# A change to a kernel

A Trainium2 kernel in raw Bass. Each change is traced through the code before it is run; then its result is given, and at the end why.

## The inputs

From the reference program:

~~~python
kernel_name = 'mk_seq_preln_d2_jaxref_r8_b7c2e4'
~~~

The reference program's inputs, by name, type and shape:

~~~text
L0_attn_x: float32 [8, 1024, 128]
L0_attn_Wq: float32 [256, 128]
L0_attn_Wkv_down: float32 [64, 128]
L0_attn_Wk_up: float32 [256, 64]
L0_attn_Wv_up: float32 [256, 64]
L0_attn_Wo: float32 [128, 256]
L0_ffn_gate_w: float32 [14, 128]
L0_ffn_w1: float32 [14, 128, 256]
L0_ffn_b1: float32 [14, 256]
L0_ffn_w2: float32 [14, 256, 128]
L0_ffn_b2: float32 [14, 128]
L1_attn_Wq: float32 [128, 128]
L1_attn_Wk: float32 [128, 128]
L1_attn_Wv: float32 [128, 128]
L1_attn_Wo: float32 [128, 128]
L1_ffn_router_w: float32 [8, 128]
L1_ffn_W1: float32 [8, 128, 512]
L1_ffn_b1: float32 [8, 512]
L1_ffn_W2: float32 [8, 512, 128]
L1_ffn_b2: float32 [8, 128]
~~~

## The kernel

This version passes the check below. Parts that the changes do not touch are left out, as marked.

~~~python
from contextlib import ExitStack
import concourse.bass as bass
from concourse import mybir
F32 = mybir.dt.float32
BF16 = mybir.dt.bfloat16
F16 = mybir.dt.float16
I32 = mybir.dt.int32
U32 = mybir.dt.uint32
ALU = mybir.AluOpType
ACT = mybir.ActivationFunctionType
AX = mybir.AxisListType
P = 128
B, T, D = 8, 1024, 128
NTOK = B * T
TILES = NTOK // P
G = 4
GT = G * P
GROUPS = TILES // G
H0, DH0, LR = 8, 32, 64
HW0 = H0 * DH0
UNITS = B * H0
KT = T // P
# ... lines 23 to 28 left out
E0, F0 = 14, 256
E1, F1 = 8, 512
BT = 256
REGION = NTOK + BT
# ... lines 33 to 76 left out
def project(nc, c, X, x_in, w, q2, k2, v0, ESCALE):
    with ExitStack() as ctx:
        def sb(name, shape, dt=F32):
            return ctx.enter_context(nc.sbuf_tensor(name, shape, dt))
# ... lines 81 to 92 left out
        p_xT = ctx.enter_context(nc.psum_tensor("pj_pxT", [P, GT], F32))
        p_lat = ctx.enter_context(nc.psum_tensor("pj_plat", [P, GT], F32))
        p_qk = ctx.enter_context(nc.psum_tensor("pj_pqk", [P, 4, GT], F32))
        p_v = ctx.enter_context(nc.psum_tensor("pj_pv", [P, G, HW0], F32))
# ... lines 97 to 105 left out
        def after(g, n=1):
# ... lines 107 to 111 left out
        def from_first(eng, sem, value):
            if not (isinstance(value, int) and value <= 0):
                eng.wait_ge(sem, value)
# ... lines 115 to 155 left out
        def _(pe):
            def turn(g):
# ... lines 158 to 160 left out
                for t in range(G):
                    mm = nc.tensor.transpose(p_xT[:, t * P:(t + 1) * P], xn[:, t, :], c["ident"][:, :])
                mm.then_inc(pxT_d, 1)
            def iteration(g):
                n = number(g)
                if exists(g):
# ... lines 167 to 170 left out
                    for cc in range(2):
                        mm = nc.tensor.matmul(p_qk[:, cc, :], wq[:, cc * P:(cc + 1) * P], xT[:, :], start=True, stop=True)
# ... lines 173 to 175 left out
                    for cc in range(2):
                        mm = nc.tensor.matmul(p_qk[:, 2 + cc, :], wku[:, cc * P:(cc + 1) * P], lat[:, :], start=True, stop=True)
# ... lines 178 to 180 left out
                if exists(g):
                    from_first(pe, v_d, n)
                    for t in range(G):
                        mm = nc.tensor.matmul(p_v[:, t, :], lat[:, t * P:(t + 1) * P], wvu[:, :], start=True, stop=True)
# ... lines 185 to 188 left out
            nc.tensor.matmul(norms[:, 0:HW0 + LR], c["ones"][:, :], squares[:, 0:HW0 + LR], start=True, stop=True)
            nc.tensor.matmul(norms[:, 512:512 + HW0], c["ones"][0:LR, :], squares[0:LR, HW0 + LR:2 * HW0 + LR],
                             start=True, stop=True).then_inc(norms_d, 1)
# ... lines 192 to 196 left out
        def _(act):
# ... lines 198 to 202 left out
            def normalise(g):
# ... lines 204 to 206 left out
                for t in range(G):
                    last = nc.scalar.activation(xn[:, t, :], x_of(g)[:, t, :], ACT.Identity,
# ... lines 209 to 231 left out
        def _(dve):
            def moments(g):
                n = number(g)
                apart(dve, x_arrived[g[1]], (g[0] + 1) * 16, passed)
                for t in range(G):
                    last = nc.vector.bn_stats(stats[:, t, :], x_of(g)[:, t, :])
                last.then_inc(stats_d, 1)
                apart(dve, stats_d, 2 * n + 1, passed)
                for t in range(G):
                    last = nc.vector.bn_aggr(mv[:, t, :], stats[:, t, :])
# ... lines 242 to 265 left out
            def bounds():
# ... lines 267 to 269 left out
                nc.vector.tensor_reduce(bound[:, 1:2], norms[:, 512:512 + HW0], AX.X, ALU.max).then_inc(bounds_d, 1)
                nc.vector.tensor_reduce(bound[:, 2:3], norms[:, HW0:HW0 + LR], AX.X, ALU.add).then_inc(bounds_d, 1)
# ... lines 272 to 277 left out
                def step(ins):
                    n[0] += 1
                    ins.then_inc(bounds_d, 1)
                    dve.wait_ge(bounds_d, n[0])
# ... lines 282 to 290 left out
            def iteration(g):
# ... lines 292 to 298 left out
                if exists(g):
# ... lines 300 to 303 left out
                    nc.vector.tensor_copy(vs[:, :, half * G:(half + 1) * G, :].rearrange("p h k d -> p k h d"),
                                          p_v[:, :, :].rearrange("p k (h d) -> p k h d", h=H0)).then_inc(v_d, 1)
# ... lines 306 to 314 left out
RING = SCORES + 1
SCORE_BANKS = tuple(i % 3 for i in range(SLOTS * SCORES - 4)) + (0, 1, 0, 2)
MAX_BANKS = tuple(i % 2 for i in range(SLOTS * RING))
POOL_SUMS = (1, 2, 3, 4)
def last_use(banks, i):
    return next(d for d in range(1, len(banks)) if banks[i - d] == banks[i])
def attend(nc, c, X, GATE, SLOT, tabs, q2, k2, v0, o0, inv0, xs, xn0, W0, w, ESCALE):
    with ExitStack() as ctx:
        def sb(name, shape, dt=F32):
            return ctx.enter_context(nc.sbuf_tensor(name, shape, dt))
        sem = semaphores(ctx, nc, "at", True)
        KA, KB = 3 * DH0, 3 * DH0 + 2
        Q = T // 4
# ... lines 328 to 340 left out
        p_o = [ctx.enter_context(nc.psum_tensor(f"p_o{i}", [P, 2, Q], F32)) for i in range(2)]
# ... lines 342 to 346 left out
        (ones_d, max_scores, max_read, max_row, max_T, max_parts, max_hi_d, max_in, scores,
         probs_d, pv_d, sum_p_d, den_d, od_d, inv_d, o_d, passed) = (
            sem(f"{n}") for n in ("ones", "max_scores", "max_read", "max_row", "max_T",
                                     "max_parts", "max_hi_d", "max_in", "scores", "probs", "pv",
                                     "sum_p", "den", "od", "inv", "o", "passed"))
        ST, NX, FIRST = KT, 3, 12
        wo, wg, oT = sb("r_wo", [P, 2, D]), sb("r_wg", [P, E0]), [sb(f"r_oT{i}", [P, 2, GT]) for i in range(2)]
        xn = [[sb(f"r_xn{i}{j}", [P, G, D]) for j in range(2)] for i in range(NX)]
# ... lines 355 to 377 stand in the diff
        rows_out = [sem(f"rows_out{i}") for i in range(NX)]
        kept = [sem(f"kept{i}") for i in range(NX)]
        PV0, O0, OD0, INV0, DEN0, SP0, ONE = SLOTS * KT, SLOTS, 2, 2, 3, len(POOL_SUMS) + 1, 1
        LOADS, LAST = 5, UNITS - 1
        block = ctx.enter_context(nc.Block())
        def from_first(eng, sem, value):
            if value > 0:
                eng.wait_ge(sem, value)
        def group_of(T_, g):
            return T_[:, g * GT:(g + 1) * GT].rearrange("p (t d) -> p t d", t=G)
        def sequence(gap, piece):
            b, rest = divmod(gap - FIRST - piece, H0)
            return b if rest == 0 and 0 <= b < B else None
        @block.sync
        def _(sp):
            def load(u):
# ... lines 394 to 398 left out
                sp.dma_start(qa[s][0:2 * DH0, :], parts(q2, slice(0, 1)).broadcast_to([DH0, 2, T])).then_inc(operands_in[s], 16)
# ... lines 400 to 422 left out
            def spread_inverses(u):
                apart(sp, inv_stored, ONE + (u + 1) * 16, passed)
                apart(sp, o_d, O0 + u - 1, passed)
                sp.dma_start(inv[u % 2][:, :], inv0[u:u + 1].rearrange("o (j q) -> (o j) q", j=4).unsqueeze(1)
                             .broadcast_to([4, DH0, Q])).then_inc(inv_in[u % 2], 16)
# ... lines 428 to 436 left out
            def keep_rows(b):
                apart(sp, xn_d, 2 * b + 2, passed)
                for i in range(2):
                    sp.dma_start(xn0[:, (2 * b + i) * GT:(2 * b + i + 1) * GT],
                                 xn[b % NX][i][:, :, :].rearrange("p t d -> p (t d)")).then_inc(kept[b % NX], 16)
# ... lines 442 to 453 left out
            sp.dma_start(W0[:, :, W:W + D], w["b2"].unsqueeze(0).broadcast_to([P, E0, D])).then_inc(weights_in, 16)
            load(SLOTS)
            sp.wait_ge(zeros_d, 1)
# ... lines 457 to 481 left out
            sp.wait_ge(tabs_d, 1 + TAIL_STEPS)
            zero_tails(sp, xs, lambda e: zeros[:, :, :], tabs, range(0, E0 // 2), E0, tails_out[0])
            sp.wait_ge(weights_in, (E0 + 4) * 16)
            sp.wait_ge(surplus_out, surplus_of(2, E0) * 16)
            for i in range(NX):
                sp.wait_ge(kept[i], len(range(i, B, NX)) * 32)
            sp.wait_ge(tails_out[0], E0 // 2 * 16)
        @block.gpsimd
        def _(pool):
            def normalise(u):
                pool.wait_ge(inv_in[u % 2], ONE + (u // 2 + 1) * 16)
# ... lines 493 to 503 stand in the diff
            def head(u):
                i = u % 2
                pool.wait_ge(den_d, DEN0 + u - 1)
# ... lines 507 to 519 left out
            nc.gpsimd.memset(zeros[:, :, :], 0.0).then_inc(zeros_d, 1)
            pool.wait_ge(zeros_d, 1)
            pool.sem_inc(sum_p_d, SP0)
            pool.sem_inc(o_d, O0)
            for u in range(UNITS):
# ... lines 525 to 531 stand in the diff
                pool.wait_ge(rows_out[i], len(range(i, B, NX)) * ST * 2 * 16)
        def max_place(s, n):
            return s * RING + (n if n < TURN else n + 1)
        def max_bank(s, n):
# ... lines 536 to 543 left out
        def _(pe):
            def max_bank_read(u, place):
                at = place % RING - last_use(MAX_BANKS, place)
                ago, at = (1, at + RING) if at < 0 else (0, at)
# ... lines 548 to 550 left out
                elif u >= ago:
                    pe.wait_ge(max_read, (u - ago) * SCORES + (at if at < TURN else at - 1) + 1)
            def max_half(u, n):
# ... lines 554 to 557 left out
                for j in range(4):
                    mm = nc.tensor.matmul(max_bank(s, n)[j * DH0:(j + 1) * DH0, :],
# ... lines 560 to 562 left out
                mm.then_inc(max_scores, 1)
# ... lines 564 to 568 left out
                nc.tensor.matmul(turn_bank(s)[0:KT, 0:P], rowmax[:, :], c["ident"][:, :], start=True, stop=True,
                                 tile_position=(0, 0)).then_inc(max_T, 1)
            def score(u, k, h):
# ... lines 572 to 578 left out
                for j in range(4):
                    cols = slice(k * P + j * DH0, k * P + (j + 1) * DH0)
                    mm = nc.tensor.matmul(score_bank(s, k, h)[j * DH0:(j + 1) * DH0, :], ka[s][:, cols], qa[s][:, q],
                                          start=True, stop=True, tile_position=(0, j * DH0))
                mm.then_inc(scores, 1)
            def spread(u, col, lhs, rhs, start, stop):
                for j in range(4):
                    mm = nc.tensor.matmul(p_o[u % 2][j * DH0:(j + 1) * DH0, col, :], lhs, rhs[:, j * Q:(j + 1) * Q],
# ... lines 587 to 593 left out
            def denominators(u):
                pe.wait_ge(sum_p_d, SP0 + (u + 1) * len(POOL_SUMS))
                spread(u, 1, c["ones"][:, 0:DH0], sum_p[u % 2], False, False)
                for k in range(len(POOL_SUMS) + 1, KT):
                    last = spread(u, 1, c["ones"][:, 0:DH0], probs[k], False, k == KT - 1)
                last.then_inc(den_d, 1)
            def key_tile(u, k):
                nxt = (u, k + 2) if k + 2 < KT else (u + 1, k + 2 - KT)
                for h in range(2):
                    if nxt[0] < UNITS:
                        score(*nxt, h)
                    if u + 2 < UNITS:
                        max_half(u + 2, 2 * k + h)
                values(u, k)
            def attention(b, i):
                pe.wait_ge(oT_in[i], (b + 1) * 32)
                if i:
                    pe.wait_ge(x_d, 2 * b + 1)
                else:
# ... lines 613 to 618 stand in the diff
                                              start=(cc == 0), stop=(cc == 1))
                mm.then_inc(y_d, 1)
            def turn(b, i):
                pe.wait_ge(xn_d, 2 * b + i + 1)
                if i:
                    pe.wait_ge(shift_d, 2 * b + 1)
# ... lines 625 to 630 stand in the diff
            def logits(b, i):
                pe.wait_ge(xT_d, 2 * b + i + 1)
                for t in range(G):
                    mm = nc.tensor.matmul(gate_ps[:, t, :], xT[:, t * P:(t + 1) * P], wg[:, :], start=True, stop=True)
                mm.then_inc(gate_d, 1)
            def ranks(b):
                pe.wait_ge(shift_d, 2 * b + 2)
# ... lines 638 to 646 stand in the diff
                    logits(b, 0)
                b = sequence(gap, 6)
                if b is not None:
                    logits(b, 1)
            def behind(gap):
                b = sequence(gap, 0)
                if b == 0:
                    pe.wait_ge(weights_in, (E0 + 4) * 16)
                if b is not None:
                    attention(b, 0)
                b = sequence(gap, 1)
                if b is not None:
                    attention(b, 1)
                b = sequence(gap, 4)
                if b is not None:
                    turn(b, 0)
# ... lines 663 to 669 stand in the diff
            pe.sem_inc(den_d, DEN0)
            pe.wait_ge(ones_d, SLOTS)
            for n in range(SCORES):
                max_half(0, n)
# ... lines 674 to 694 left out
            turn(B - 2, 0)
            logits(B - 2, 0)
            turn(B - 2, 1)
            logits(B - 2, 1)
            ranks(B - 2)
            for i in range(2):
                attention(B - 1, i)
            for i in range(2):
# ... lines 703 to 711 stand in the diff
                act.wait_ge(den_d, DEN0 + u + 1)
                act.wait_ge(o_d, O0 + u - SLOTS + 1)
                nc.scalar.copy(od[u % SLOTS][:, :, :], p_o[u % 2][:, :, :]).then_inc(od_d, 1)
# ... lines 715 to 717 left out
            def normalise(b, i, t):
                if t == 0:
                    act.wait_ge(rstd_d, 2 * b + 2)
                    from_first(act, rows_out[b % NX], b // NX * ST * 2 * 16)
                    from_first(act, kept[b % NX], b // NX * 32)
                ins = nc.scalar.activation(xn[b % NX][i][:, t, :], group_of(X, 2 * b + i)[:, t, :], ACT.Identity,
# ... lines 724 to 726 left out
            def copy_turned(b, i):
                act.wait_ge(pxT_d, 2 * b + i + 1)
                nc.scalar.copy(xT[:, :], p_r[:, :]).then_inc(xT_d, 1)
# ... lines 730 to 735 stand in the diff
                    if b is not None:
                        normalise(b, 0, k - 4)
                else:
                    b = sequence(h, 5)
                    if b is not None:
                        normalise(b, 1, k)
                if k == 6:
                    for i in range(2):
                        b = sequence(h, 5 + i)
                        if b is not None:
                            copy_turned(b, i)
# ... lines 747 to 752 stand in the diff
                    if k == 4:
                        b = sequence(u, 4)
                        if b is not None:
# ... lines 756 to 762 left out
                        act.wait_ge(sum_p_d, SP0 + (u - 1) * len(POOL_SUMS) + 1 + (POOL_SUMS.index(k) if k else 0))
                    for h in range(2):
                        act.wait_ge(scores, u * SCORES + 2 * k + h + 1)
                        nc.scalar.activation(probs[k][:, h * HALF:(h + 1) * HALF], score_bank(u % SLOTS, k, h)[:, :], ACT.Exp,
                                             scale=ESCALE[:, 0:1]).then_inc(probs_d, 1)
                    behind_tile(u, k)
            for b in range(B - 2, B):
                roots(b)
                for i in range(2):
                    for t in range(G):
                        normalise(b, i, t)
# ... lines 774 to 779 stand in the diff
        @block.vector
        def _(dve):
            def half_max(u, n):
                dve.wait_ge(max_scores, u * SCORES + n + 1)
                nc.vector.reduce_max(halfmax[u % 2][:, n // 2, n % 2:n % 2 + 1], max_bank(u % SLOTS, n)[:, :], AX.X).then_inc(max_read, 1)
            def row_maxima(u):
                dve.wait_ge(max_read, (u + 1) * SCORES)
                nc.vector.reduce_max(rowmax[:, :], halfmax[u % 2][:, :, :], AX.X).then_inc(max_row, 1)
            def split_maxima(u):
# ... lines 789 to 793 left out
                nc.vector.scalar_tensor_tensor(out=max_lo[:, :], in0=turned, scalar=-1.0 / MAX_UNIT,
                                               in1=max_hi[:, :], op0=ALU.mult, op1=ALU.subtract).then_inc(max_parts, 1)
            def invert(u):
                dve.wait_ge(few_in, ONE + (u + 1) * 16)
                nc.vector.reciprocal(few[u % 2][:, :], few[u % 2][:, :]).then_inc(inv_d, 1)
            def add_attention(b, i):
                g = 2 * b + i
                dve.wait_ge(y_d, g + 1)
                nc.vector.tensor_tensor(group_of(X, g), group_of(X, g), y_ps, ALU.add).then_inc(x_d, 1)
                dve.wait_ge(x_d, g + 1)
                for t in range(G):
                    last = nc.vector.bn_stats(stats[:, i * G + t, :], group_of(X, g)[:, t, :])
                last.then_inc(stats_d, 1)
                dve.wait_ge(stats_d, 2 * g + 1)
                for t in range(G):
                    last = nc.vector.bn_aggr(mv[:, i * G + t, :], stats[:, i * G + t, :])
                last.then_inc(stats_d, 1)
# ... lines 811 to 814 left out
            def scales(b):
                dve.wait_ge(root_d, b + 1)
                nc.vector.reciprocal(rstd[:, :], rstd[:, :]).then_inc(rstd_d, 1)
# ... lines 818 to 820 left out
            def shift_logits(b, i):
                g = 2 * b + i
                dve.wait_ge(gate_d, g + 1)
                nc.vector.tensor_reduce(top[:, :], gate_ps, AX.X, ALU.max).then_inc(top_d, 1)
                dve.wait_ge(top_d, g + 1)
                nc.vector.tensor_tensor(prob[:, i * G:(i + 1) * G, :], gate_ps, top[:, :].unsqueeze(2).broadcast_to([P, G, E0]),
                                        ALU.subtract).then_inc(shift_d, 1)
            def best_two(b):
                dve.wait_ge(exp_d, b + 1)
                nc.vector.tensor_reduce(total[:, :], prob[:, :, :], AX.X, ALU.add).then_inc(choice, 1)
# ... lines 831 to 839 stand in the diff
            def find_experts(b):
                dve.wait_ge(choice, 4 * b + 4)
# ... lines 842 to 886 stand in the diff
                    shift_logits(b, 0)
                b = sequence(gap, 6)
                if b is not None:
                    shift_logits(b, 1)
                b = sequence(gap, 8)
                if b is not None:
                    find_experts(b)
                b = sequence(gap, 1)
                if b is not None:
                    add_attention(b, 0)
                b = sequence(gap, 2)
                if b is not None:
# ... lines 899 to 914 stand in the diff
            def segment(u):
                if u + 1 < UNITS:
                    row_maxima(u + 1)
                for n in range(SCORES):
                    if n == TURN:
                        if u + 1 < UNITS:
                            split_maxima(u + 1)
                        if u >= 2:
                            invert(u - 2)
                        route(u - 1)
                    if u + 2 < UNITS:
# ... lines 926 to 933 stand in the diff
            for n in range(SCORES):
                if n == TURN:
                    split_maxima(0)
                half_max(1, n)
            for u in range(UNITS):
# ... lines 939 to 941 left out
            apart(dve, den_d, DEN0 + UNITS, passed)
            dve.wait_ge(o_d, O0 + UNITS - 2)
            nc.vector.reciprocal(inv[end][:, :], p_o[end][:, 1, :]).then_inc(last_inv, 1)
# ... lines 945 to 954 stand in the diff
                        add_attention(b, i)
                    scales(b)
                for i in range(2):
# ... lines 958 to 974 stand in the diff
        ins.then_inc(done, 1)
        n[0] += 1
        dve.wait_ge(done, n[0])
    R = NTOK // BT
    region = tabs["region"]
    step(nc.vector.tensor_scalar(region[:, :], c["iota"][:, 0:experts], float(REGION), None, ALU.mult))
    step(nc.vector.tensor_tensor(tabs["tail"][:, :], region[:, :], count, ALU.add))
    cmp, used, upto, zero = tabs["cmp"], tabs["used"], tabs["upto"], tabs["zero"]
    ge, past, first, live = tabs["ge"], tabs["past"], tabs["first"], tabs["live"]
    step(nc.vector.memset(zero[:, :], 0.0))
    step(nc.vector.tensor_scalar(cmp[:, 0:R], c["iota"][:, 0:R], float(BT), None, ALU.mult))
# ... lines 986 to 991 left out
    shape = [P, blocks, experts]
    step(nc.vector.tensor_tensor(je, c["iota"][:, 0:blocks].unsqueeze(2).broadcast_to(shape),
                                 upto[:, :].unsqueeze(1).broadcast_to(shape), ALU.is_ge))
# ... lines 995 to 997 left out
    step(nc.vector.tensor_tensor(first[:, :], c["iota"][:, 0:blocks], first[:, :], ALU.subtract))
    step(nc.vector.tensor_scalar(first[:, :], first[:, :], float(BT), None, ALU.mult))
    step(nc.vector.tensor_scalar(live[:, :], past[:, :], float(REGION), None, ALU.mult))
    step(nc.vector.tensor_tensor(tabs["row"][:, :], first[:, :], live[:, :], ALU.add))
    step(nc.vector.tensor_scalar(tabs["expert"][:, :], past[:, :], float(experts - 1), None, ALU.min))
def find_rows(nc, dve, tabs, experts, SLOT, done):
    def step(n, ins):
        ins.then_inc(done, 1)
        dve.wait_ge(done, n)
    region, used, upto = tabs["region"], tabs["used"], tabs["upto"]
    slotf, over, jump = tabs["slotf"], tabs["over"], tabs["jump"]
    shape = [P, slotf.shape[1], experts - 1]
    step(1, nc.vector.tensor_tensor(upto[:, :], upto[:, :], used[:, :], ALU.subtract))
# ... lines 1011 to 1023 stand in the diff
    wide = {"cmp": 128, "region": experts, "used": experts, "upto": experts, "zero": experts, "past": blocks, "first": blocks,
            "ge": max(blocks, NTOK // BT) * experts, "live": blocks, "jump": experts - 1, "slotf": slots,
            "moved": slots}
    tabs = {n: ctx.enter_context(nc.sbuf_tensor(f"{name}_{n}", [P, w], F32)) for n, w in wide.items()}
    tabs["over"] = ctx.enter_context(nc.sbuf_tensor(f"{name}_over", [P, slots, experts - 1], F32))
    for n, w in (("row", blocks), ("expert", blocks), ("tail", experts)):
        tabs[n] = ctx.enter_context(nc.sbuf_tensor(f"{name}_{n}", [P, w], I32))
    return tabs
# ... lines 1032 to 1039 left out
def experts(nc, c, name, odd, E, F, act_fn, tabs, blocks, surplus, weights, xs, ys, named, kept=()):
    with ExitStack() as ctx:
        def sb(n, shape, dt=F32):
            return ctx.enter_context(nc.sbuf_tensor(f"{name}_{n}", shape, dt))
        sem = semaphores(ctx, nc, name, odd)
        def ps(n, shape):
            return ctx.enter_context(nc.psum_tensor(f"{name}_{n}", shape, F32))
# ... lines 1047 to 1068 left out
        def turn(pe, j, s, q):
            pe.wait_ge(rows_in[s], (q + 1) * 16)
            for t in range(NT):
                mm = nc.tensor.transpose(p_xT[s % 2][:, t * P:(t + 1) * P], xb[s][:, t, 0:D], c["ident"][:, :])
            mm.then_inc(pxT_d, 1)
        def hidden(pe, j, s, q):
            pe.wait_ge(taken, j + 1)
            pe.wait_ge(xT_d, j + 1)
            for f in range(NF):
                mm = nc.tensor.matmul(p_h[s % 2][:, f, :], w1[s][:, f * P:(f + 1) * P], xT[s % 2][:, :], start=True, stop=True)
            mm.then_inc(ph_d, 1)
        def outputs(pe, j, s, q):
            pe.wait_ge(h_d, j + 1)
            pe.wait_ge(y_d, Y0 + j - 1)
            for t in range(NT):
                for f in range(NF):
                    mm = nc.tensor.matmul(p_y[s % 2][:, t * P:(t + 1) * P], h[s % 2][:, f, t * P:(t + 1) * P], w2[s][:, f, :],
                                          start=(f == 0), stop=(f == NF - 1))
            mm.then_inc(py_d, 1)
# ... lines 1088 to 1091 left out
        def activate(act, j, s, q):
            act.wait_ge(ph_d, PH0 + j + 1)
            act.wait_ge(py_d, PY0 + j - 1)
            for f in range(NF):
                last = nc.scalar.activation(h[s % 2][:, f, :], p_h[s % 2][:, f, :], act_fn, bias=b1[s][:, f:f + 1])
            last.then_inc(h_d, 1)
        def add_bias(dve, j, s, q):
            apart(dve, sent, SENT0 + j - AHEAD + 1, passed)
            out_of = p_y[s % 2][:, 0:BT].rearrange("p (t d) -> p t d", t=NT)
            if named:
# ... lines 1102 to 1104 left out
                nc.vector.tensor_tensor(y[s][:, :, :], xb[s][:, :, D + 1:2 * D + 1],
                                        b2[s].unsqueeze(1).broadcast_to([P, NT, D]), ALU.add).then_inc(plus_d, 1)
# ... lines 1107 to 1135 left out
            def step(r, k):
                for offset, part in parts:
                    m = k + offset
                    part(eng, r * AHEAD + m, m % AHEAD, r + m // AHEAD)
# ... lines 1140 to 1209 left out
def linear(nc, c, X, XN, GATE, SLOT, BESTP, HOT, W1, w, ys):
    with ExitStack() as ctx:
        def sb(name, shape, dt=F32):
            return ctx.enter_context(nc.sbuf_tensor(f"ln_{name}", shape, dt))
        sem = semaphores(ctx, nc, "ln", True)
        def ps(name, shape):
            return ctx.enter_context(nc.psum_tensor(f"ln_{name}", shape, F32))
        wqkv, wo, wr = sb("wqkv", [P, 3 * D]), sb("wo", [P, D]), sb("wr", [P, E1])
        slot = [sb(f"slot{i}", [P, G * 2], I32) for i in range(2)]
# ... lines 1219 to 1231 left out
        top, total = sb("top", [P, G]), sb("total", [P, G])
        shifted, prob, rank = (sb(n, [P, G, E1]) for n in ("shifted", "prob", "rank"))
# ... lines 1234 to 1238 left out
        S = {n: sem(n) for n in (
            "w_in", "ones", "mask", "x_a", "x_c", "stats_a", "stats_c", "root_a", "root_c",
            "rstd_a", "rstd_c", "xn_a", "xn_c", "pxT_a", "pxT_c", "xT_a", "xT_c", "qkv", "qk", "v", "pqT", "qT",
            "kc", "kv", "st", "raw", "state", "cum", "prev", "prod", "o", "poT", "oT", "y", "kept", "logits", "shift",
            "exp", "passed", "w1_in", "moe", "clip", "den", "num", "sum", "eps", "slots", "gated", "top", "router")}
# ... lines 1244 to 1246 left out
        def after(g, n=1):
# ... lines 1248 to 1252 left out
        def from_first(eng, name, value):
            if not (isinstance(value, int) and value <= 0):
                eng.wait_ge(S[name], value)
# ... lines 1256 to 1282 left out
        def _(pool):
# ... lines 1284 to 1327 left out
            def outer(g, t):
# ... lines 1329 to 1331 left out
                shape = [P, H1, DH1, DH1]
# ... lines 1333 to 1354 left out
        def _(pe):
            def turned(src, done):
                for t in range(G):
                    mm = nc.tensor.transpose(p_T[:, t * P:(t + 1) * P], src[:, t, :], c["ident"][:, :])
# ... lines 1359 to 1375 left out
                nc.tensor.transpose(p_T[:, 0:P], qk[t % 2][:, 0:D], c["ident"][:, :]).then_inc(S["pqT"], 1)
            def sums(g, t):
# ... lines 1378 to 1381 left out
                for a in range(3):
                    z = min(512, KV1 + D - a * 512)
                    mm = nc.tensor.matmul(p_cum[:, a, 0:z], c["tri"][:, :], kv[t % 2][:, a * 512:a * 512 + z],
# ... lines 1385 to 1400 left out
            def output_rows(g):
# ... lines 1402 to 1404 left out
                for t in range(G):
                    mm = nc.tensor.matmul(p_y[:, t, :], oT[:, t * P:(t + 1) * P], wo[:, :], start=True, stop=True)
# ... lines 1407 to 1418 left out
            def router(g):
                n = number(g)
                pe.wait_ge(S["xT_c"], n + 1)
                for t in range(G):
                    mm = nc.tensor.matmul(p_y[:, 0, t * E1:(t + 1) * E1], xT["c"][:, t * P:(t + 1) * P], wr[:, :], start=True, stop=True)
# ... lines 1424 to 1600 left out
                nc.vector.tensor_reduce(top[:, :], logits, AX.X, ALU.max).then_inc(S["top"], 1)
# ... lines 1602 to 1650 left out
            nc.vector.tensor_scalar(order[:, :], c["iota"][:, 0:E1], -1.0, float(E1), ALU.mult, ALU.add).then_inc(S["eps"], 1)
# ... lines 1652 to 1654 left out
def capacity(nc, c, X, XN, BESTP, HOT, tabs, xs):
    with ExitStack() as ctx:
        def sb(name, shape, dt=F32):
            return ctx.enter_context(nc.sbuf_tensor(f"cp_{name}", shape, dt))
        sem = semaphores(ctx, nc, "cp", False)
        ET = [P, E1, TILES]
        p_of, place, tiles_before, reset = (sb(n, ET) for n in ("p_of", "place", "before", "reset"))
        cmp, equal, keep = (sb(n, ET, F16) for n in ("cmp", "equal", "keep"))
        count, level, room, start, zero, first_of = (sb(n, [P, E1]) for n in ("count", "level", "room", "start", "zero", "first_of"))
        SPLIT = P // E1
        PER = NTOK // SPLIT
        own, stri, ones = (sb(n, [P, P], F16) for n in ("own", "stri", "ones"))
        turned, probs, above = sb("turned", [P, E1 // 2, P]), sb("probs", [P, PER]), sb("above", [P, PER])
        trial, rise, base = (sb(n, [P, 1]) for n in ("trial", "rise", "base_"))
        part = sb("part", [P, 1], F16)
        slotf, token = sb("slotf", [P, TILES]), sb("token", [P, TILES])
        R = 4
        xn = [sb(f"xn{s}", [P, G, 2 * D + 1]) for s in range(R)]
        slot = [sb(f"slot{s}", [P, G], I32) for s in range(R)]
        zeros = sb("zeros", [P, E1 + surplus_of(1, E1), BT // P, 2 * D + 1])
        p_count = ctx.enter_context(nc.psum_tensor("cp_p_count", [P, 512], F32))
        p_turned = ctx.enter_context(nc.psum_tensor("cp_p_turned", [P, E1 // 2, P], F32))
# ... lines 1677 to 1679 left out
            sem(n) for n in ("step", "counted", "total", "loop", "ranks", "slots", "copied", "surplus_out", "tails_out", "passed"))
        own_d, hot_d, pturned_d, turned_d, probs_in, tried, level_d, kept_d = (
            sem(n) for n in ("own", "hot", "pturned", "turned", "probs_in", "tried", "level", "kept"))
        tokens_d, sent, masks_d = sem("tokens"), sem("sent"), sem("masks")
        rows_out = [sem(f"rows_out{s}") for s in range(R)]
# ... lines 1685 to 1691 left out
                mm = nc.tensor.transpose(p_turned[:, b, :], p_of[:, 2 * b:2 * b + 2, :].rearrange("p e t -> p (e t)"), c["ident"][:, :])
# ... lines 1693 to 1698 left out
            nc.tensor.matmul(p_count[:, 0:E1], c["ones"][:, :], level[:, :], start=True, stop=True).then_inc(total_d, 1)
            pe.wait_ge(counted, 1)
            nc.tensor.matmul(p_count[:, 0:E1], c["ones"][:, :], count[:, :], start=True, stop=True).then_inc(total_d, 1)
# ... lines 1702 to 1709 left out
            def step(ins):
                n[0] += 1
                ins.then_inc(step_d, 1)
                dve.wait_ge(step_d, n[0])
# ... lines 1714 to 1716 left out
            step(nc.vector.tensor_scalar(start[:, :], c["iota"][:, 0:E1], float(REGION), None, ALU.mult))
# ... lines 1718 to 1823 left out
def program(nc, a, out, upto=99):
    with ExitStack() as ctx:
        def sb(n, shape, dt=F32):
            return ctx.enter_context(nc.sbuf_tensor(n, shape, dt))
        def dram(n, shape, dt=F32):
            return nc.dram_tensor(n, shape, dt, kind="Internal").ap()
        c = {n: sb(f"c_{n}", [P, P]) for n in ("ident", "tri", "stri", "ones", "iota")}
        X = sb("X", [P, TILES * D])
# ... lines 1832 to 1834 left out
        GATE, SLOT = sb("GATE", [P, TILES * 2]), sb("SLOT", [P, TILES * 2], I32)
# ... lines 1836 to 1884 left out
~~~

## The check

Each version is built for the chip and then run in the instruction-level simulator with its race detector on. The run must end, and the outputs must be finite and agree with the reference within bounds. A version can fail by a data race, a semaphore race, a deadlock, NaN or inf, wrong values, a read of memory that it has not written, or a refusal by the build. The simulator fills memory that was never written with NaN and refuses most reads of bytes that still belong to an earlier tile.

## Change 1, to the kernel above

~~~diff
--- before.py
+++ after.py
@@ -355,23 +355,21 @@
         slot = [sb(f"r_slot{i}", [P, ST * 2], I32) for i in range(NX)]
         stats, mv, rstd, shift = sb("r_stats", [P, ST, 6]), sb("r_mv", [P, ST, 2]), sb("r_rstd", [P, ST]), sb("r_shift", [P, ST])
         xT = sb("r_xT", [P, GT])
-        top, total, prob = sb("r_top", [P, G]), sb("r_total", [P, ST]), sb("r_prob", [P, ST, E0])
+        top, total, sums, prob = sb("r_top", [P, G]), sb("r_total", [P, ST]), sb("r_sums", [P, TILES]), sb("r_prob", [P, ST, E0])
         best, at = sb("r_best", [P, ST, 8]), sb("r_at", [P, ST, 8], U32)
-        atf, slotf = sb("r_atf", [P, ST, 2]), sb("r_slotf", [P, ST, 2])
-        hot, both = sb("r_hot", [P, ST, 2, E0]), sb("r_both", [P, ST, E0])
-        seen = sb("r_seen", [P, ST + 1, E0])
-        now, start = sb("r_now", [P, E0]), sb("r_start", [P, E0])
-        place, placed = sb("r_place", [P, ST, E0]), sb("r_placed", [P, ST, 2, E0])
+        hot, both = sb("r_hot", [P, 2, ST, E0]), sb("r_both", [P, ST, E0])
+        now, start, base = sb("r_now", [P, E0]), sb("r_start", [P, E0]), sb("r_base", [P, E0])
+        placed = sb("r_placed", [P, 2, ST, E0])
         zeros = sb("r_zeros", [P, BT // P, D])
         p_r = ctx.enter_context(nc.psum_tensor("p_r", [P, HALF], F32))
         y_ps = p_r[:, :].rearrange("p (t d) -> p t d", t=G)
         gate_ps = p_r[:, 0:G * E0].rearrange("p (t e) -> p t e", e=E0)
-        pos_ps = p_r[:, 0:ST * E0].rearrange("p (t e) -> p t e", e=E0)
+        pos_ps = p_r[:, 0:(ST + 1) * E0].rearrange("p (t e) -> p t e", e=E0)
         (y_d, x_d, stats_d, var_d, root_d, rstd_d, xn_d, pxT_d, xT_d, gate_d, top_d, shift_d, exp_d,
-         choice, best_d, hot_d, seen_d, now_d, pos_d, pos_read, places, slot_d, noted, gates_d, count_d, tabs_d, zeros_d, set_d,
+         choice, best_d, hot_d, pos_d, pos_read, base_d, places, slot_d, gates_d, tabs_d, zeros_d, set_d,
          surplus_out, found) = (
             sem(n) for n in ("y", "x", "stats", "var", "root", "rstd", "xn", "pxT", "xT", "gate", "top", "shift", "exp",
-                             "choice", "best", "hot", "seen", "now", "pos", "pos_read", "places", "slot", "noted", "gates", "count",
+                             "choice", "best", "hot", "pos", "pos_read", "base", "places", "slot", "gates",
                              "tabs", "zeros", "set", "surplus_out", "found"))
         tails_out = [sem(f"tails_out{i}") for i in range(2)]
         oT_in = [sem(f"oT_in{i}") for i in range(2)]
@@ -493,11 +491,14 @@
                 pool.wait_ge(o_out[u % 2], ONE + u // 2 * 16)
                 nc.gpsimd.tensor_tensor(ot[u % 2][:, :], od[u % SLOTS][:, 0, :], inv[u % 2][:, :], ALU.mult).then_inc(o_d, 1)
             def scatter(h, half):
-                b = next((m for m in range(B) if 0 <= h - FIRST - 14 - m * H0 < H0), None)
+                b = next((m for m in range(B) if 0 <= h - FIRST - 13 - m * H0 < H0), None)
                 if b is None:
                     return
-                n = 2 * (h - FIRST - 14 - b * H0) + half
+                n = 2 * (h - FIRST - 13 - b * H0) + half
                 i, t, k = n // 8, n // 2 % G, n % 2
+                if n == 0:
+                    pool.wait_ge(places, 2 * b + 2)
+                    nc.gpsimd.tensor_copy(slot[b % NX][:, :], tabs["slotf"][:, b * ST * 2:(b + 1) * ST * 2]).then_inc(slot_d, 1)
                 apart(pool, slot_d, b + 1, passed)
                 pool.indirect_dma_start(xs[:, :], bass.IndirectOffsetOnAxis(ap=slot[b % NX][:, n:n + 1], axis=0),
                                         xn[b % NX][i][:, t, :], None).then_inc(rows_out[b % NX], 16)
@@ -525,7 +526,7 @@
                 head(u)
             for u in range(UNITS - 3, LAST):
                 normalise(u)
-            for h in range(UNITS, FIRST + 14 + B * H0):
+            for h in range(UNITS, FIRST + 13 + B * H0):
                 for half in range(2):
                     scatter(h, half)
             for i in range(NX):
@@ -613,6 +614,7 @@
                     from_first(pe, shift_d, 2 * b)
                 if b == B - 1:
                     pe.wait_ge(pos_read, B - 1)
+                    pe.wait_ge(base_d, B - 1)
                 for t in range(G):
                     for cc in range(2):
                         mm = nc.tensor.matmul(y_ps[:, t, :], oT[i][:, cc, t * P:(t + 1) * P], wo[:, cc, :],
@@ -625,6 +627,7 @@
                 else:
                     pe.wait_ge(x_d, 2 * b + 2)
                     from_first(pe, pos_read, b)
+                    from_first(pe, base_d, b)
                 for t in range(G):
                     mm = nc.tensor.transpose(p_r[:, t * P:(t + 1) * P], xn[b % NX][i][:, t, :], c["ident"][:, :])
                 mm.then_inc(pxT_d, 1)
@@ -638,9 +641,14 @@
                 if b + 1 < B - 1:
                     pe.wait_ge(x_d, 2 * b + 4)
                 pe.wait_ge(hot_d, b + 1)
-                pe.wait_ge(seen_d, (b + 1) * ST)
-                nc.tensor.matmul(pos_ps, c["stri"][:, :], both[:, :, :], start=True, stop=False)
-                nc.tensor.matmul(pos_ps, c["ones"][:, :], seen[:, 0:ST, :], start=False, stop=True).then_inc(pos_d, 1)
+                from_first(pe, base_d, b)
+                nc.tensor.matmul(pos_ps, c["ident"][:, :], base[:, :].unsqueeze(1).broadcast_to([P, ST + 1, E0]),
+                                 start=True, stop=False, skip_group_check=True)
+                nc.tensor.matmul(pos_ps[:, 0:ST, :], c["stri"][:, :], both[:, :, :], start=False, stop=False, skip_group_check=True)
+                for t in range(ST):
+                    mm = nc.tensor.matmul(pos_ps[:, t + 1:ST + 1, :], c["ones"][:, :], both[:, t:t + 1, :].broadcast_to([P, ST - t, E0]),
+                                          start=False, stop=(t == ST - 1), skip_group_check=True)
+                mm.then_inc(pos_d, 1)
             def in_front(gap):
                 b = sequence(gap, 5)
                 if b is not None:
@@ -663,7 +671,7 @@
                 b = sequence(gap, 5)
                 if b is not None:
                     turn(b, 1)
-                b = sequence(gap, 11)
+                b = sequence(gap, 10)
                 if b is not None:
                     ranks(b)
             pe.sem_inc(pv_d, PV0)
@@ -703,9 +711,6 @@
                 turn(B - 1, i)
                 logits(B - 1, i)
             ranks(B - 1)
-            pe.wait_ge(pos_read, B)
-            pe.wait_ge(seen_d, B * ST + 1)
-            nc.tensor.matmul(p_r[:, 0:E0], c["ones"][:, :], seen[:, 0, :], start=True, stop=True).then_inc(count_d, 1)
         @block.scalar
         def _(act):
             def keep_outputs(u):
@@ -730,6 +735,12 @@
             def exponentials(b):
                 act.wait_ge(shift_d, 2 * b + 2)
                 nc.scalar.activation(prob[:, :, :], prob[:, :, :], ACT.Exp).then_inc(exp_d, 1)
+            def keep_bests(b):
+                act.wait_ge(choice, 4 * b + 4)
+                nc.scalar.copy(GATE[:, b * ST * 2:(b + 1) * ST * 2].rearrange("p (t k) -> p t k", k=2), best[:, :, 0:2]).then_inc(gates_d, 1)
+            def keep_base(b):
+                act.wait_ge(pos_d, b + 1)
+                nc.scalar.copy(base[:, :], pos_ps[:, ST, :]).then_inc(base_d, 1)
             def behind_tile(h, k):
                 if k >= 4:
                     b = sequence(h, 4)
@@ -747,6 +758,12 @@
                     b = sequence(h, 7)
                     if b is not None:
                         exponentials(b)
+                    b = sequence(h, 9)
+                    if b is not None:
+                        keep_bests(b)
+                    b = sequence(h, 11)
+                    if b is not None:
+                        keep_base(b)
             act.sem_inc(od_d, OD0)
             for u in range(UNITS):
                 for k in range(KT):
@@ -774,6 +791,8 @@
                 for i in range(2):
                     copy_turned(b, i)
                 exponentials(b)
+                keep_bests(b)
+                keep_base(b)
             act.wait_ge(tabs_d, 1 + TAIL_STEPS)
             zero_tails(act, xs, lambda e: zeros[:, :, :], tabs, range(E0 // 2, E0), E0, tails_out[1])
             act.wait_ge(tails_out[1], (E0 - E0 // 2) * 16)
@@ -831,9 +850,11 @@
                 dve.wait_ge(choice, 4 * b + 1)
                 nc.vector.reciprocal(total[:, :], total[:, :]).then_inc(choice, 1)
                 dve.wait_ge(choice, 4 * b + 2)
-                nc.vector.tensor_tensor(prob[:, :, :], prob[:, :, :], total[:, :].unsqueeze(2).broadcast_to([P, ST, E0]),
-                                        ALU.mult).then_inc(choice, 1)
+                nc.vector.scalar_tensor_tensor(out=prob[:, :, :], in0=prob[:, :, :], scalar=1.0,
+                                               in1=total[:, :].unsqueeze(2).broadcast_to([P, ST, E0]),
+                                               op0=ALU.mult, op1=ALU.mult).then_inc(choice, 1)
                 dve.wait_ge(choice, 4 * b + 3)
+                from_first(dve, gates_d, b)
                 for t in range(ST):
                     last = nc.vector.max(best[:, t, :], prob[:, t, :])
                 last.then_inc(choice, 1)
@@ -842,45 +863,33 @@
                 for t in range(ST):
                     last = nc.vector.max_index(at[:, t, :], best[:, t, :], prob[:, t, :])
                 last.then_inc(best_d, 1)
-                dve.wait_ge(best_d, 3 * b + 1)
-                nc.vector.tensor_copy(atf[:, :, :], at[:, :, 0:2]).then_inc(best_d, 1)
-                dve.wait_ge(best_d, 3 * b + 2)
-                nc.vector.tensor_tensor(hot[:, :, :, :], c["iota"][:, 0:E0].unsqueeze(1).unsqueeze(1).broadcast_to([P, ST, 2, E0]),
-                                        atf[:, :, :].unsqueeze(3).broadcast_to([P, ST, 2, E0]), ALU.is_equal).then_inc(best_d, 1)
-                dve.wait_ge(best_d, 3 * b + 3)
+                dve.wait_ge(best_d, 2 * b + 1)
+                for k in range(2):
+                    last = nc.vector.scalar_tensor_tensor(out=hot[:, k, :, :], in0=at[:, :, k].unsqueeze(2).broadcast_to([P, ST, E0]), scalar=1.0,
+                                                          in1=c["iota"][:, 0:E0].unsqueeze(1).broadcast_to([P, ST, E0]),
+                                                          op0=ALU.mult, op1=ALU.is_equal)
+                last.then_inc(best_d, 1)
+                dve.wait_ge(best_d, 2 * b + 2)
                 from_first(dve, pos_d, b)
-                nc.vector.tensor_tensor(both[:, :, :], hot[:, :, 0, :], hot[:, :, 1, :], ALU.add).then_inc(hot_d, 1)
-            def count_tiles(b):
-                dve.wait_ge(hot_d, b + 1)
-                from_first(dve, now_d, b)
-                from_first(dve, pos_d, b)
-                nc.vector.tensor_copy(seen[:, 0, :], seen[:, ST, :]).then_inc(seen_d, 1)
-                for t in range(ST - 1):
-                    dve.wait_ge(seen_d, b * ST + t + 1)
-                    nc.vector.tensor_tensor(seen[:, t + 1, :], seen[:, t, :], both[:, t, :], ALU.add).then_inc(seen_d, 1)
-                dve.wait_ge(seen_d, (b + 1) * ST)
-                nc.vector.tensor_tensor(seen[:, ST, :], seen[:, ST - 1, :], both[:, ST - 1, :], ALU.add).then_inc(now_d, 1)
+                nc.vector.scalar_tensor_tensor(out=both[:, :, :], in0=hot[:, 0, :, :], scalar=1.0, in1=hot[:, 1, :, :],
+                                               op0=ALU.mult, op1=ALU.add).then_inc(hot_d, 1)
             def find_slots(b):
                 dve.wait_ge(pos_d, b + 1)
-                nc.vector.tensor_tensor(place[:, :, :], pos_ps, start[:, :].unsqueeze(1).broadcast_to([P, ST, E0]), ALU.add).then_inc(pos_read, 1)
+                nc.vector.tensor_tensor(placed[:, :, :, :], hot[:, :, :, :],
+                                        pos_ps[:, 0:ST, :].unsqueeze(1).broadcast_to([P, 2, ST, E0]), ALU.mult).then_inc(pos_read, 1)
                 dve.wait_ge(pos_read, b + 1)
-                nc.vector.tensor_tensor(placed[:, :, :, :], hot[:, :, :, :], place[:, :, :].unsqueeze(2).broadcast_to([P, ST, 2, E0]),
-                                        ALU.mult).then_inc(places, 1)
-                dve.wait_ge(places, 2 * b + 1)
-                nc.vector.tensor_reduce(slotf[:, :, :], placed[:, :, :, :], AX.X, ALU.add).then_inc(places, 1)
-                dve.wait_ge(places, 2 * b + 2)
-                from_first(dve, rows_out[b % NX], b // NX * ST * 2 * 16)
-                nc.vector.tensor_copy(slot[b % NX][:, :], slotf[:, :, :].rearrange("p t k -> p (t k)")).then_inc(slot_d, 1)
-                nc.vector.tensor_copy(SLOT[:, b * ST * 2:(b + 1) * ST * 2], slotf[:, :, :].rearrange("p t k -> p (t k)")).then_inc(noted, 1)
-            def gates(b):
-                nc.vector.tensor_tensor(total[:, :], best[:, :, 0], best[:, :, 1], ALU.add).then_inc(gates_d, 1)
-                dve.wait_ge(gates_d, 3 * b + 1)
-                nc.vector.tensor_scalar(total[:, :], total[:, :], 1e-10, None, ALU.max).then_inc(gates_d, 1)
-                dve.wait_ge(gates_d, 3 * b + 2)
-                nc.vector.reciprocal(total[:, :], total[:, :]).then_inc(gates_d, 1)
-                dve.wait_ge(gates_d, 3 * b + 3)
-                nc.vector.tensor_tensor(GATE[:, b * ST * 2:(b + 1) * ST * 2].rearrange("p (t k) -> p t k", k=2), best[:, :, 0:2],
-                                        total[:, :].unsqueeze(2).broadcast_to([P, ST, 2]), ALU.mult)
+                nc.vector.tensor_reduce(tabs["slotf"][:, b * ST * 2:(b + 1) * ST * 2].rearrange("p (t k) -> p k t", k=2), placed[:, :, :, :],
+                                        AX.X, ALU.add).then_inc(places, 2)
+            def gates():
+                pairs = GATE[:, :].rearrange("p (t k) -> p t k", k=2)
+                dve.wait_ge(gates_d, B)
+                nc.vector.tensor_tensor(sums[:, :], pairs[:, :, 0], pairs[:, :, 1], ALU.add).then_inc(gates_d, 1)
+                dve.wait_ge(gates_d, B + 1)
+                nc.vector.tensor_scalar(sums[:, :], sums[:, :], 1e-10, None, ALU.max).then_inc(gates_d, 1)
+                dve.wait_ge(gates_d, B + 2)
+                nc.vector.reciprocal(sums[:, :], sums[:, :]).then_inc(gates_d, 1)
+                dve.wait_ge(gates_d, B + 3)
+                nc.vector.tensor_tensor(pairs, pairs, sums[:, :].unsqueeze(2).broadcast_to([P, TILES, 2]), ALU.mult)
             def route(gap):
                 b = sequence(gap, 5)
                 if b is not None:
@@ -899,16 +908,10 @@
                     add_attention(b, 1)
                 b = sequence(gap, 11)
                 if b is not None:
-                    count_tiles(b)
+                    find_slots(b)
                 b = sequence(gap, 3)
                 if b is not None:
                     scales(b)
-                b = sequence(gap, 12)
-                if b is not None:
-                    find_slots(b)
-                b = sequence(gap, 13)
-                if b is not None:
-                    gates(b)
                 b = sequence(gap, 7)
                 if b is not None:
                     best_two(b)
@@ -926,8 +929,7 @@
                         half_max(u + 2, n)
             dve.sem_inc(inv_d, INV0)
             nc.vector.tensor_scalar(start[:, :], c["iota"][:, 0:E0], float(REGION), None, ALU.mult).then_inc(set_d, 1)
-            nc.vector.memset(seen[:, :, :], 0.0).then_inc(set_d, 1)
-            dve.wait_ge(set_d, 2)
+            nc.vector.tensor_scalar(base[:, :], c["iota"][:, 0:E0], float(REGION), None, ALU.mult).then_inc(set_d, 1)
             for n in range(SCORES):
                 half_max(0, n)
             row_maxima(0)
@@ -945,10 +947,8 @@
             dve.wait_ge(last_inv, 1)
             dve.wait_ge(o_out[end], ONE + (UNITS // 2 - 1) * 16)
             nc.vector.tensor_tensor(ot[end][:, :], p_o[end][:, 0, :], inv[end][:, :], ALU.mult).then_inc(last_o, 1)
-            count_tiles(B - 3)
+            find_slots(B - 3)
             scales(B - 2)
-            find_slots(B - 3)
-            gates(B - 3)
             for b in range(B - 2, B):
                 if b == B - 1:
                     for i in range(2):
@@ -958,17 +958,16 @@
                     shift_logits(b, i)
                 best_two(b)
                 find_experts(b)
-                count_tiles(b)
                 find_slots(b)
-                gates(b)
-            dve.wait_ge(now_d, B)
-            nc.vector.tensor_copy(seen[:, 0, :], seen[:, ST, :]).then_inc(seen_d, 1)
-            dve.wait_ge(count_d, 1)
-            nc.vector.tensor_copy(now[:, :], p_r[:, 0:E0]).then_inc(tabs_d, 1)
+            dve.wait_ge(set_d, 2)
+            dve.wait_ge(base_d, B)
+            nc.vector.tensor_tensor(now[:, :], base[:, :], start[:, :], ALU.subtract).then_inc(tabs_d, 1)
             dve.wait_ge(tabs_d, 1)
             block_table(nc, dve, c, now[:, :], E0, blocks_of(2, E0), tabs, tabs_d, 1)
-            dve.wait_ge(noted, B)
+            dve.wait_ge(places, 2 * B)
+            dve.wait_ge(slot_d, B)
             find_rows(nc, dve, tabs, E0, SLOT[:, :], found)
+            gates()
 def block_table(nc, dve, c, count, experts, blocks, tabs, done, n0):
     n = [n0]
     def step(ins):
@@ -1011,13 +1010,12 @@
     step(2, nc.vector.scalar_tensor_tensor(out=upto[:, :], in0=upto[:, :], scalar=float(BT), in1=region[:, :],
                                            op0=ALU.mult, op1=ALU.subtract))
     step(3, nc.vector.tensor_tensor(jump[:, :], upto[:, 1:experts], upto[:, 0:experts - 1], ALU.subtract))
-    step(4, nc.vector.tensor_copy(slotf[:, :], SLOT))
-    step(5, nc.vector.tensor_tensor(over[:, :, :], slotf[:, :].unsqueeze(2).broadcast_to(shape),
+    step(4, nc.vector.tensor_tensor(over[:, :, :], slotf[:, :].unsqueeze(2).broadcast_to(shape),
                                     region[:, 1:experts].unsqueeze(1).broadcast_to(shape), ALU.is_ge))
-    step(6, nc.vector.tensor_tensor(over[:, :, :], over[:, :, :], jump[:, :].unsqueeze(1).broadcast_to(shape), ALU.mult))
-    step(7, nc.vector.tensor_reduce(tabs["moved"][:, :], over[:, :, :], AX.X, ALU.add))
-    step(8, nc.vector.tensor_tensor(slotf[:, :], slotf[:, :], tabs["moved"][:, :], ALU.add))
-    step(9, nc.vector.tensor_copy(SLOT, slotf[:, :]))
+    step(5, nc.vector.tensor_tensor(over[:, :, :], over[:, :, :], jump[:, :].unsqueeze(1).broadcast_to(shape), ALU.mult))
+    step(6, nc.vector.tensor_reduce(tabs["moved"][:, :], over[:, :, :], AX.X, ALU.add))
+    step(7, nc.vector.tensor_tensor(slotf[:, :], slotf[:, :], tabs["moved"][:, :], ALU.add))
+    step(8, nc.vector.tensor_copy(SLOT, slotf[:, :]))
 TAIL_STEPS = 2
 def tables(ctx, nc, name, choices, experts):
     blocks, slots = blocks_of(choices, experts), choices * TILES
~~~

### Trace

1. Hunks in order.
- Declarations: `sums`, `base` added; `atf`, `slotf`, `seen`, `place` dropped; `hot`, `placed` become [P,2,ST,E0]; `pos_ps` gets 9 rows; four semaphores go, `base` comes.
- Pool: scatter offset 14 becomes 13; pool now fills `slot` from `tabs["slotf"]`; tail range follows.
- PE: `base_d` waits in attention and turn; `ranks` rebuilt from 10 matmuls, moved from gap 11 to 10; count matmul dropped.
- ACT: `keep_bests` and `keep_base`, at h 9, h 11 and in the tail.
- DVE: `best_two`, `find_experts`, `find_slots`, `gates` rewritten; `count_tiles` gone; set-up and tail changed.
- `find_rows`: the copy from SLOT dropped, steps renumbered.

2. Space and shape. `sums` adds 256 bytes per partition and `base` 56; `seen` frees 504 and `place` 448. Space shrinks. `pos_ps` is 9*14 = 126 fp32 columns, 504 bytes in one bank.

3. Does `ranks` compute the right numbers? The identity matmul with start=True writes `base` over all 126 columns and sets their bits. `stri` adds to rows 0..7. At t=0 the `ones` matmul covers rows 1..8 with `both[:, 0:1, :]` broadcast to 8; at t=3 rows 4..8, width 5; at t=7 row 8, width 1. Row t holds base + own-tile rank + all earlier tiles; row 8 holds base + all eight. No second start=True falls inside the group. The sums are integers below 14*8448 = 118272, exact in fp32.

4. First `base`: who orders the DVE write before PE reads it? `from_first(pe, base_d, 0)` waits for nothing and `dve.wait_ge(set_d, 2)` was removed. PE does wait `hot_d, b + 1`, raised by a DVE instruction issued far later. The Trainium skill's ScalarE page is not needed here; its TensorE page states DVE is strict FIFO, and the DVE has passed many waits in between. `hot_d` closes it.

5. Later `base`: `keep_base(b)` waits `pos_d, b + 1`, raised by the last matmul, so PE has finished reading the old base. `ranks(b+1)` waits `base_d` at b+1. For b=6, the wait is 6, met by `keep_base(5)` at h=12+11+40=63, still in the loop. For b=7, `keep_base(6)` is in the ACT tail, and `attention(7, 0)` waits `base_d, 7`. ACT reaches it after `exponentials(6)`; it needs `ranks(6)`, issued before attention(7). No cycle.

6. p_r reuse. `ranks(b)` at gap 10 overwrites y of batch b+1, whose reader `add_attention(b+1, 1)` is also gap 10; `pe.wait_ge(x_d, 2 * b + 4)` holds it. The next writer is `turn(b+1, 0)` at gap 12, which waits `pos_read, b+1` and `base_d, b+1`. At b=7 both appear in attention. Both readers are covered.

7. Could moving `ranks` one gap forward deadlock? `hot_d` comes from DVE gap 8. The `x_d` wait has the pattern of `attention(b, 1)`, gap 1 on both engines. ACT h 11 follows PE gap 10, as `copy_turned` at h 6 follows turn at gap 5, itself waiting on DVE gap 5. The chain is no longer than that. For b=5 the gap moves 63 to 62; the calls of `behind` lie in left-out lines 674 to 694, so a separate `ranks(B - 3)` there cannot be excluded.

8. `best`: `keep_bests(b)` waits `choice, 4 * b + 4`, after all eight `max`. Overwriting at b+1 waits `gates_d, b+1`. ACT takes `gates_d` to 8; DVE adds 9, 10, 11 only after `wait_ge(gates_d, B)`, and every smaller wait precedes that. One value, one meaning. GATE is [P,128], `pairs` [P,64,2], `sums` [P,64].

9. `find_experts`: `best_d` now rises twice per batch: 1, 2; 3, 4; 15, 16; the waits 2b+1 and 2b+2 agree. `at` is U32 in a tensor input; the VectorE page says integers convert to fp32, exact for 0..13. Both inputs start at partition 0. `hot` is reused after `find_slots(b)`, gap 11 against gap 16, and `pos_read` was awaited. `both` waits `pos_d, b`.

10. `find_slots`: one PSUM input, [P,2,8,14] on both sides. The reduction gives [P,2,8] and writes slotf as `p k t`, so element 2t+k is choice k of tile t. `then_inc(places, 2)` gives 2b+2, matching the pool's wait; there is no wait on the odd value. The increment of 2 on a compute instruction departs from the skill overview's "by 1", though raw waits at 2b+2 are consistent; a refusal is not shown by any printed line.

11. `slot` reuse: the DVE's wait on `rows_out` disappeared. Does pool at b=3 overwrite slot[0] under the DMAs of b=0? ACT `normalise(3, 0, 0)` waits `rows_out[0]` at 256, the full count of 16 scatters. Its xn_d leads to turn, xT, logits, shift, exp, choice, hot, pos, then places 8, which pool awaits. Ordered transitively; b=7 against b=4 likewise (512).

12. Pool delay: at h=25+8b it needs DVE segment 24+8b, one behind, the old spacing (26 against 25). The tail runs h to 88; batch 7 uses 81..88. The copy precedes `apart(pool, slot_d, b + 1, passed)`.

13. `find_rows`: the removed copy once wrote slotf. Now eight reductions fill columns 0..127, and `places, 2 * B` is awaited; `slot_d, B` protects the pool's last read from step 7's overwrite. The printed caller is attend only; capacity takes no SLOT. `now` = base − start gives per-expert totals, after `set_d, 2` and `base_d, B`.

14. Bank conflict: `keep_base` on ACT and the multiply on DVE both read p_r after `pos_d`. In the loop ACT reads in unit 11 and DVE at TURN in segment 12, after PE has consumed later probs from ACT. For b=5, `den_d` of unit 63 follows probs(63,7), after keep_base at k=6. In the tail, b=6 and 7, nothing orders the two reads: both start on `pos_d`. The PSUM page counts read with read in one bank and quadrant as a collision on silicon. No data hazard exists, since neither writes; whether the simulator's detector treats two reads as a conflict is not shown.

15. Weighing. Counts, values and write hazards close. The riskiest new access is the unordered pair of reads in the tail; against a later write it is closed by `pos_read` with `base_d`, but read against read it stays open. Next come the left-out PE lines 674 to 694 and the increment of 2. The forecast is a pass, with a data race by bank conflict as the main alternative.

Verdict before the run: it passes the check (chance of passing: 70 in 100).

### Result

The version failed with a data race.

~~~text
PsumBankConflict: PSUM bank conflict (core 0): Activation READ(p_r) and the earlier DVE READ(p_r) both use PSUM bank 7, partitions 0-31, and nothing orders them: the earlier instruction is DVE instruction #1865 and engine Activation is only synchronized with DVE instructions through #1864.
Prior Instruction I-26204 : DVE TensorTensor wait:S[at_pos]>=7 out=[dt.float32@r_placed_set:[[224, 128], [1, 224]]] in=[dt.float32@r_hot_set:[[224, 128], [1, 224]], dt.float32@p_r_set:[[512, 128], [0, 2], [1, 112]]] op=AluOpType.mult  update:S[at_pos_read]++1
Current Instruction I-22931 : ACT TensorCopy wait:S[at_pos]>=7 out=[dt.float32@r_base_set:[[14, 128], [1, 14]]] in=[dt.float32@p_r_set+112:[[512, 128], [1, 14]]]  update:S[at_base]++1
~~~

## Trying a fix

Step 14 found it: `pos_d` at 7 is b=6, where `find_slots(6)` (DVE #1865) and `keep_base(6)` on ACT read bank 7, ordered only through #1864. The DVE can wait for `base_d`; the reverse wait, in `keep_base` as the loop calls it now, would hold ACT's unit 11 for DVE segment 12.

~~~diff
--- before.py
+++ after.py
@@ -876,4 +876,5 @@
             def find_slots(b):
                 dve.wait_ge(pos_d, b + 1)
+                dve.wait_ge(base_d, b + 1)
                 nc.vector.tensor_tensor(placed[:, :, :, :], hot[:, :, :, :],
                                         pos_ps[:, 0:ST, :].unsqueeze(1).broadcast_to([P, 2, ST, E0]), ALU.mult).then_inc(pos_read, 1)
~~~

Every `find_slots(b)` now reads after ACT has finished `keep_base(b)`, so b=7, the same slip, is closed too. `keep_base(b)` needs only `pos_d` and earlier ACT work; in the loop it sits in unit 11, one before the DVE's segment 12, and in the tail it precedes ACT's next batch, so no cycle appears. No space changes. A fault in the untested final table or gate code could still show. Chance of passing: 87 in 100.

The patched version passed the check.

The run confirms the missing order between the two reads and shows no second fault; the patched version was not run on a chip. The patch cures it for every batch. In the tail it gives up the possible overlap of ACT's copy with the DVE's multiply, which is the collision itself, and it makes the DVE's `pos_d` wait redundant. A wait on `pos_read` before the two tail calls of `keep_base` would be another place; that was not run.

## Why change 1 failed

The deciding rule is in the message and on the PSUM page of the Trainium skill: two engines must be ordered per bank and quadrant, reads against reads included, whatever columns they read. Before the change only the DVE read the ranks in `p_r`, so its own queue kept those reads apart.

On a chip the kernel can go wrong when the reads overlap: that page measured PSUM_COLLISION and wrong data for ScalarE reads against VectorE reads. Wrong placements or a wrong base could follow.

The trace in hindsight. Step 14 set its pair aside with "No data hazard exists, since neither writes" and left open whether the detector counts two reads. The stated check names data races without saying whether a PSUM bank conflict is one, but the PSUM page counts reads against reads, and the result shows that the detector does too. Step 15 still forecast a pass, although the missing order in the tail is certain on every schedule.

The other doubts did not fail. The patched version keeps `then_inc(places, 2)` and the move of `ranks` to gap 10. The recounted values of `best_d`, `gates_d`, `rows_out` and the scatter range hold.

To carry over. When a change adds a read of a PSUM bank by a second engine, check that it is ordered against each access by another engine to the same bank and quadrant, reads and disjoint columns included; two waits on the producer's one semaphore value do not order the readers. Check the tail apart from the loop, where other semaphore chains may supply the order.
